# A change to a kernel

A Trainium2 kernel in raw Bass. Each change is traced through the code before it is run; then its result is given, and at the end why.

## The inputs

From the reference program:

~~~python
kernel_name = 'mk_sandwich_d1_jaxref_r8_9dc564'
~~~

The reference program's inputs, by name, type and shape:

~~~text
L0_attn_x: float32 [8, 256, 128]
L0_attn_W_qkv: float32 [128, 384]
L0_attn_b_qkv: float32 [384]
L0_attn_W_out: float32 [128, 128]
L0_attn_b_out: float32 [128]
L0_attn_rel_bias: float32 [257, 16]
L0_ffn_w1_w: float32 [512, 128]
L0_ffn_w1_s: float32 [512]
L0_ffn_w2_w: float32 [512, 128]
L0_ffn_w2_s: float32 [512]
L0_ffn_h1_w: float32 [512, 512]
L0_ffn_h1_s: float32 [512]
L0_ffn_h2_w: float32 [512, 512]
L0_ffn_h2_s: float32 [512]
L0_ffn_w3_w: float32 [128, 512]
L0_ffn_w3_s: float32 [128]
~~~

## The kernel

This version passes the check below. Parts that the changes do not touch are left out, as marked.

~~~python
import concourse.bass as bass
from concourse import mybir
from contextlib import ExitStack
F32 = mybir.dt.float32
F32R = mybir.dt.float32r
I32 = mybir.dt.int32
AX = mybir.AxisListType
ALU = mybir.AluOpType
ACT = mybir.ActivationFunctionType
B, S, D = 8, 256, 128
H, DK = 16, 8
HID = 512
# ... lines 13 to 21 left out
CH = 512
NCH = TOK // CH
TPC = CH // P
BPC = CH // S
NK = HID // P
PAIRS = H // 2
GROUPS = H // 4
# ... lines 29 to 33 left out
RANGES = 2
RPAIRS = PAIRS // RANGES
# ... lines 36 to 41 left out
UNITS = ((0, 2), (2, 2), (4, 4), (8, 4), (12, 4))
# ... lines 43 to 45 left out
BY_PE = (7,)
BY_DVE = (2, 5)
LAST_BY_DVE = (1, 2, 4, 5, 6)
LOW_AT_SLOT = {2 * s + k: 2 * i + k for i, s in enumerate(BY_PE) for k in range(2)}
# ... lines 50 to 60 left out
def build(nc, x, wq, wk, wv, bqk, brows, bv, wo, bo, ext, w1, s1, w2, s2, h1, h1s, h2, h2s, w3, w3s,
          ident_in, out):
    ctx = ExitStack()
    with ctx:
        def sb(name, shape, dt=F32):
            return ctx.enter_context(nc.sbuf_tensor(name, shape, dt))
        def sem(name):
            return ctx.enter_context(nc.semaphore(name))
        ident = sb("ident", [P, P])
        identr = sb("identr", [P, P], F32R)
        wq_sb = sb("wq_sb", [P, D])
        wk_sb = sb("wk_sb", [P, D])
        wv_sb = sb("wv_sb", [P, D])
        wo_sb = sb("wo_sb", [P, D])
        bq_sb = sb("bq_sb", [P, 2])
# ... lines 76 to 84 left out
        mhalf = sb("mhalf", [P, TPC])
        table_loaded = sb("table_loaded", [P, 1])
# ... lines 87 to 103 left out
        rows_at = lo_at + 2 * len(BY_PE) * WIN
        room = sb("room", [P, max(rows_at + 4 * PAIRS * S, 2 * NK * CH * SLOTS)], F32R)
        table_hi = room[:, hi_at:lo_at].rearrange("p (h c) -> p h c", h=H)
        table_lo = room[:, lo_at:rows_at].rearrange("p (h c) -> p h c", h=2 * len(BY_PE))
# ... lines 108 to 112 left out
        mx = sb("mx", [P, RANGES, TPB, 2, RPAIRS])
        mrow = sb("mrow", [2 * RPAIRS, RANGES, S], F32R)
        zeros = sb("zeros", [2 * PAIRS, S], F32R)
        ones = sb("ones", [2 * PAIRS, S], F32R)
        blank = sb("blank", [P, P], F32R)
# ... lines 118 to 120 left out
        oT = sb("oT", [P, 2, GROUPS, S])
# ... lines 122 to 132 left out
        gate = raw[:, :, :].rearrange("p h c -> p (h c)")[:, 0:2 * CH].rearrange("p (a n) -> p a n", a=2)
# ... lines 134 to 137 left out
        pv = ctx.enter_context(nc.psum_tensor("pv", [P, 512], F32))
        misc = ctx.enter_context(nc.psum_tensor("misc", [P, 512], F32))
        bank = [place[0][:, 0, :], place[0][:, 1, :], place[1][:, 0, :], place[1][:, 1, :],
                place[2][:, 0, :], place[2][:, 1, :], pv[:, :], misc[:, :]]
        TBANK, QBANK, KBANK, VBANK = (7, 7, 6, 7, 7), (None, 5, 6, 7, 7), (None, 4, 7, 7, 7), (6, 6, 6, 7, 7)
        T_AT, V_AT = (0, S, 0, 0, 0), (0, S, 0, 0, 0)
        GBANK = ((0, 1), (2, 3))
        A1_BANK = ((4, 5, 6, 0), (1, 2, 3, 4), (6, 4, 5, 0), (1, 2, 3, 6))
        A2_BANK = ((5, 6, 0, 1), (2, 3, 4, 5), (4, 5, 0, 1), (2, 3, 6, 4))
        Y3_BANK, BACK_BANK = (5, 0), (1, 2)
        def max_tile(i):
            return place[1 + i % 2 if i < PAIRS else i % 3]
        def score_tile(i):
            return place[i % 3]
        SHARED = PAIRS - 2
        q_dram = nc.dram_tensor("q_parts", (2, P, TOK), F32, kind="Internal").ap()
# ... lines 154 to 160 stand in the diff
        raw_in = [sem(f"raw_in{s}") for s in range(PAIRS)]
        scales_in = sem("scales_in")
        ffn_w_in = [sem(f"ffn_w_in{i}") for i in range(5)]
        const_set = sem("const_set")
        blank_set = sem("blank_set")
        bq_scaled = sem("bq_scaled")
        identr_set = sem("identr_set")
        ones_set = sem("ones_set")
        extra_in = sem("extra_in")
# ... lines 170 to 173 left out
        row_zeros = sem("row_zeros")
        row_w_set = [sem(f"row_w_set{i}") for i in range(2)]
# ... lines 176 to 186 left out
        xT_set = sem("xT_set")
# ... lines 188 to 195 left out
        rows_in = [[sem(f"rows_in{r}{p}") for p in range(2)] for r in range(RANGES)]
        mrow_in = [sem(f"mrow_in{r}") for r in range(RANGES)]
# ... lines 198 to 200 left out
        mrow_set = sem("mrow_set")
# ... lines 202 to 205 left out
        pv_ready = sem("pv_ready")
        oT_set = sem("oT_set")
# ... lines 208 to 253 left out
            return ffn_parts[:, slot, 0, k, :], ffn_parts[:, slot, 1, k, :]
        LAST = NCH - 1
        ZERO_DMAS = 2
        MROW_DMAS = 2
        PARTS_OUT = 4 * 16
        SECOND_DMAS = 8
        ROW_DMAS = 8
        POST_MOMENTS = 2 * NU
        scale = float(1.0 / DK ** 0.5)
# ... lines 263 to 275 stand in the diff
            if 2 <= i < PAIRS:
                eng.wait_ge(ms_read, i - 1)
            elif i == PAIRS:
                eng.wait_ge(ms_read, PAIRS)
            elif i > PAIRS:
                eng.wait_ge(exp_done, i - PAIRS)
        def wait_score_place(eng, i):
            if i == 0:
                eng.wait_ge(rows_set, 2 * PAIRS)
            elif i == 1:
                eng.wait_ge(ms_read, PAIRS - 1)
            elif i + SHARED < B * PAIRS:
# ... lines 288 to 296 stand in the diff
                copy(to, src).then_inc(row_w_set[i], 1)
        def load_table(eng, s):
            eng.dma_start(raw[:, 2 * s:2 * s + 2, :],
                          bass.AP(tensor=ext.tensor, offset=2 * s * EXT,
                                  ap=[[1, P], [EXT, 2], [1, WIN]])).then_inc(raw_in[s], 16)
        def send_mrow(eng, b, r):
            eng.wait_ge(mrow_set, b * RANGES + r + 1)
            for half in range(2):
                to = 64 * half + KROWS
                eng.dma_start(q_rows[to:to + 1, b % 2, r * RPAIRS:(r + 1) * RPAIRS, :].bitcast(F32),
                              mrow[half * RPAIRS:(half + 1) * RPAIRS, r, :].bitcast(F32)).then_inc(mrow_in[r], 16)
        @block.sync
        def _(sp):
            xv = x.rearrange("(t p) d -> p t d", p=P)
            def load_x(u):
                first, tiles = UNITS[u]
                sp.dma_start(xs[:, first:first + tiles, :], xv[:, first:first + tiles, :]).then_inc(x_in[u], 16)
            load_x(0)
            sp.dma_start(ident[:, :], ident_in).then_inc(ident_loaded, 16)
            load_x(1)
            load_table(sp, 0)
            load_x(2)
            load_table(sp, 1)
            load_table(sp, 2)
            sp.wait_ge(ones_set, 2)
            for half in range(2):
                to = 64 * half + KROWS
                for rows, src in ((q_rows, zeros), (k_rows, ones)):
                    sp.dma_start(rows[to:to + 1, 1, :, :].bitcast(F32), src[0:PAIRS, :].bitcast(F32)).then_inc(extra_in, 16)
# ... lines 326 to 332 stand in the diff
                sp.dma_start(bass.AP(tensor=dram.tensor, offset=dram.offset + first * plane,
                                     ap=[[row, P], [step * plane, 2], [1, src.shape[-1]]]),
                             bass.AP(tensor=src.tensor, offset=src.offset,
                                     ap=[[at, P], [0, 2], [1, src.shape[-1]]])).then_inc(done, 16)
            def store_parts(u):
                first, tiles = UNITS[u]
                tok = slice(first * P, (first + tiles) * P)
                for i, dram in enumerate((q_dram, k_dram)):
                    sp.wait_ge(qk_hi_set, (u - 1) * 2 + i + 1)
                    hi = qk_hi[u][:, i, :].bitcast(F32)
                    if i == 0:
                        sp.dma_start(dram[0, :, tok], hi).then_inc(parts_out[u], 16)
                    else:
                        store_twice(dram[:, :, tok], 0, 2, hi, parts_out[u])
                    sp.wait_ge(qk_lo_set, (u - 1) * 2 + i + 1)
                    sp.dma_start(dram[1, :, tok], qk_lo[u][:, i, :].bitcast(F32)).then_inc(parts_out[u], 16)
            def row_dmas(b, first, pairs, done):
                for half in range(2):
                    for rows, dram, second in ((q_rows, q_dram, 0), (k_rows, k_dram, 1)):
                        for n in range(2):
                            to = 64 * half + n * 2 * DK
                            src = bass.AP(tensor=dram.tensor,
                                          offset=n * second * P * TOK + (half * HALF + first) * TOK + b * S,
                                          ap=[[H * TOK, 2 * DK], [TOK, pairs], [1, S]])
                            sp.dma_start(rows[to:to + 2 * DK, b % 2, first:first + pairs, :].bitcast(F32),
                                         src).then_inc(done, 16)
            def load_rows(b, r):
                if b % BPC == 0 and r == 0:
                    sp.wait_ge(parts_out[UNIT_OF[b]], PARTS_OUT)
                for half in range(2):
                    to = 64 * half + KROWS
                    sp.dma_start(q_rows[to:to + 1, b % 2, r * RPAIRS:(r + 1) * RPAIRS, :].bitcast(F32),
# ... lines 365 to 380 stand in the diff
                        sp.dma_start(dst, src).then_inc(scales_in, 16)
                if 1 <= b <= len(matrices):
                    at, src = matrices[b - 1]
                    sp.dma_start(w_lo[:, at:at + src.shape[-1]], src).then_inc(ffn_w_in[b - 1], 16)
                if b + 2 < B:
                    sp.wait_ge(st_ready, b * PAIRS + RPAIRS)
                    load_rows(b + 2, 0)
                if b == 0:
                    for dst, src in ((wo_sb[:, :], wo), (bo_bc[:, :], bo.broadcast_to((P, D)))):
                        sp.dma_start(dst, src).then_inc(out_w_in, 16)
                    store_parts(3)
                if b + 1 < B:
                    send_mrow(sp, b + 1, 0)
                if b == 3:
                    store_parts(4)
                if b + 2 < B:
                    sp.wait_ge(st_ready, b * PAIRS + PAIRS)
                    load_rows(b + 2, 1)
            ov = out.rearrange("(t p) d -> p t d", p=P)
            for c in range(NCH + 1):
                first, tiles = (c * TPC, TPC) if c < LAST else (LAST * TPC + (c - LAST) * TPB, TPB)
                sp.wait_ge(out_set, c + 1)
                sp.dma_start(ov[:, first:first + tiles, :], xs[:, first:first + tiles, :]).then_inc(out_done, 16)
            sp.wait_ge(out_done, (NCH + 1) * 16)
        @block.gpsimd
        def _(pool):
            nc.gpsimd.memset(mhalf[:, :], -0.5).then_inc(const_set, 1)
            nc.gpsimd.memset(zeros[:, :].bitcast(F32), 0.0).then_inc(ones_set, 1)
            nc.gpsimd.memset(ones[:, :].bitcast(F32), 1.0).then_inc(ones_set, 1)
            nc.gpsimd.memset(row_w, 0.0).then_inc(row_zeros, 1)
            nc.gpsimd.memset(vx[:, :, :, DK:VC], 1.0).then_inc(const_set, 1)
            pool.wait_ge(const_set, 2)
            def inv_std(n, width, at=0):
                pool.wait_ge(var_set, n)
                nc.gpsimd.tensor_tensor(rstd[:, at:at + width], mv[:, at:at + width, 1], mhalf[:, 0:width],
                                        ALU.pow).then_inc(rstd_set, 1)
            def x_inv_std(u):
                inv_std(u + 1, UNITS[u][1], UNITS[u][0])
            def table_high(s):
                pool.wait_ge(raw_in[s], 16)
# ... lines 421 to 439 stand in the diff
                if piece * WPIECE < 4 * CH:
                    pool.wait_ge(parts_out[3], PARTS_OUT)
                elif piece * WPIECE < 8 * CH:
                    pool.wait_ge(parts_out[4], PARTS_OUT)
                if piece == 0:
                    pool.wait_ge(xnT_ready, NU)
                    nc.gpsimd.memset(w_low_all_0, 1.0).then_inc(w_low_all_0_set, 1)
                if piece + 1 == WPIECES:
# ... lines 448 to 461 left out
                nc.gpsimd.tensor_tensor(w_low_all_0, w_low_all_0, is_0 if last else is_0.bitcast(F32),
                                        ALU.mult).then_inc(w_low_all_0_set, 1)
            for b in range(B):
# ... lines 465 to 467 left out
                for piece in SPLIT_AT[b]:
# ... lines 469 to 488 left out
        def _(dve):
            nc.vector.memset(blank[:, :].bitcast(F32), 0.0).then_inc(blank_set, 1)
            def moments(src, tiles, base, at=0):
                for t in range(tiles):
                    last = nc.vector.bn_stats(stats[:, t, :], src(t))
# ... lines 494 to 501 left out
            def normalize(dst, src, t, at=0):
                return nc.vector.tensor_scalar(dst, src, mv[:, at + t, 0:1], rstd[:, at + t:at + t + 1],
                                               ALU.subtract, ALU.mult)
            def x_moments(u):
                first, tiles = UNITS[u]
                dve.wait_ge(x_in[u], 16)
                moments(lambda t: xs[:, first + t, :], tiles, u * 2, first)
            def x_normalize(u):
                first, tiles = UNITS[u]
                dve.wait_ge(rstd_set, u + 1)
                if u >= 3:
                    dve.wait_ge(xnT_ready, 2 if u == 3 else 4)
                for t in range(tiles):
                    last = normalize(x_norm[u][:, t, :], xs[:, first + t, :], t, first)
                last.then_inc(xn_set, 1)
            def q_and_k_low(u, i):
                dve.wait_ge(qk_hi_set, (u - 1) * 2 + (i + 1))
                src = bank[(QBANK, KBANK)[i][u]][:, 0:UNITS[u][1] * P].rearrange("p (b n) -> p b n", n=S)
                nc.vector.scalar_tensor_tensor(
                    out=qk_lo[u][:, i, :].rearrange("p (b n) -> p b n", n=S),
                    in0=reverse_rows(src) if i == 0 else src, scalar=bq_sb[:, i:i + 1],
                    in1=qk_hi[u][:, i, :].bitcast(F32).rearrange("p (b n) -> p b n", n=S),
                    op0=ALU.add, op1=ALU.subtract).then_inc(qk_lo_set, 1)
            def keep_v(u):
                first, tiles = UNITS[u]
                dve.wait_ge(v_ready, u + 1)
                if u == 0:
                    dve.wait_ge(const_set, 2)
                    dve.wait_ge(bv_in, 16)
                nc.vector.tensor_tensor(
                    vx[:, first:first + tiles, :, 0:DK],
                    bank[VBANK[u]][:, V_AT[u]:V_AT[u] + tiles * P].rearrange("p (t h d) -> p t h d", t=tiles, h=H),
# ... lines 534 to 546 stand in the diff
            dve.wait_ge(brows_scaled, 1)
# ... lines 548 to 562 stand in the diff
                    mx[:, s // RPAIRS, :, :, s % RPAIRS].rearrange("p i k -> p k i"),
                    max_tile(b * PAIRS + s)[:, :, :].rearrange("p k (i n) -> p k i n", i=TPB),
                    AX.X, ALU.max, negate=True).then_inc(ms_read, 1)
            def write_bias(i):
                wait_score_place(dve, i)
                nc.vector.tensor_copy(score_tile(i)[:, :, :].rearrange("p k (j n) -> p k j n", j=2),
                                      pair_windows(raw[:, :, :], i % PAIRS)).then_inc(bias_set_dve, 1)
            base = POST_MOMENTS
            def weigh(b, it):
# ... lines 572 to 576 left out
                nc.vector.tensor_tensor(
                    on[:, it, :].rearrange("p (h d) -> p h d", h=H), heads[:, :, 0:DK],
                    rsum[:, :].rearrange("p (h o) -> p h o", o=1).broadcast_to((P, H, DK)),
                    ALU.mult).then_inc(on_set, 1)
# ... lines 581 to 602 left out
                    dve.wait_ge(zT_ready, b)
                for t in range(TPB):
                    last = normalize(z[:, t, :], xs[:, b * TPB + t, :], t)
                last.then_inc(z_set, 1)
            def z_low(b):
                dve.wait_ge(z_hi_set, b + 1)
                tok = slice(b * S, (b + 1) * S)
                nc.vector.tensor_tensor(z_parts[:, 1, tok], misc[:, 0:S], z_parts[:, 0, tok].bitcast(F32),
                                        ALU.subtract).then_inc(z_lo_set, 1)
# ... lines 612 to 625 stand in the diff
                dve.wait_ge(w_low_top_set, 1)
                nc.vector.tensor_scalar(w_low_top[:, :], w_low_top[:, :], 0.0, None,
                                        ALU.is_equal).then_inc(w_low_top_set, 1)
            def any_low():
                dve.wait_ge(w_low_row, 1)
                nc.vector.tensor_reduce(w_low_any[:, :], misc[0:1, 0:P], AX.X, ALU.max).then_inc(w_low_any_set, 1)
            for b in range(B):
                for s in range(PAIRS):
                    if b + 1 < B:
# ... lines 635 to 641 left out
                    if b == 0:
                        if s in (2, 3):
                            q_and_k_low(3, s - 2)
                        if s == 4:
                            keep_v(3)
                        if s == 6:
                            x_moments(4)
                        if s == 7:
                            x_normalize(4)
                    if b > 0:
# ... lines 652 to 661 left out
                        if s == 6:
                            second_norm(b - 1)
                            if b in (2, 3):
                                q_and_k_low(4, b - 2)
# ... lines 666 to 678 left out
            def gate_product(c, k):
# ... lines 680 to 684 left out
                nc.vector.scalar_tensor_tensor(
                    out=act_f[:, G_HALF[c], k, :], in0=bank[GBANK[k % 2][1]], scalar=hs[:, 1, k:k + 1],
                    in1=gate[:, k % 2, :], op0=ALU.mult, op1=ALU.mult).then_inc(gate_set, 1)
# ... lines 688 to 760 left out
            last_moments(1)
            last_norm(1)
            layer_low(3, 1, (0, 1, 2))
            last_moments(2)
            layer_low(3, 1, (3,))
            last_norm(2)
            for half in range(2):
                end_moments(half)
            for half in range(2):
# ... lines 770 to 777 stand in the diff
            act.wait_ge(const_set, 1)
            nc.scalar.activation(table_loaded[:, :], mhalf[:, 0:1], ACT.Exp)
            def keep_xT(u):
                act.wait_ge(xnT_ready, u + 1)
                if u == 4:
                    act.wait_ge(v_ready, 4)
                nc.scalar.copy(xT_of[u], bank[TBANK[u]][:, T_AT[u]:T_AT[u] + UNITS[u][1] * P]).then_inc(xT_set, 1)
            def q_and_k_high(u, i):
                act.wait_ge((q_ready, k_ready)[i], u)
                src = bank[(QBANK, KBANK)[i][u]][:, 0:UNITS[u][1] * P].rearrange("p (b n) -> p b n", n=S)
                nc.scalar.activation(qk_hi[u][:, i, :].rearrange("p (b n) -> p b n", n=S),
                                     reverse_rows(src) if i == 0 else src, ACT.Identity,
                                     bias=bq_sb[:, i:i + 1]).then_inc(qk_hi_set, 1)
            def row_bank(s, i):
                return bank[s % 2][:, i * S:(i + 1) * S]
            def take(s):
                act.wait_ge(row_ready, s + 1)
                if s > 1:
                    act.wait_ge(row_less, s - 1)
                for i in range(2):
                    nc.scalar.activation(taken[s % 2][:, i, :], row_bank(s, i), ACT.Identity,
                                         scale=brows_sb[:, i, PAIRS:PAIRS + 1],
                                         bias=low_bias[:, i, s:s + 1]).then_inc(taken_set, 1)
            def keep_rows(s):
                act.wait_ge(row_less, s + 1)
                for i, rows in enumerate((q_rows, k_rows)):
# ... lines 804 to 809 stand in the diff
            take(0)
            keep_xT(1)
            take(1)
            keep_rows(0)
            act.wait_ge(bq_scaled, 2)
# ... lines 815 to 833 stand in the diff
                if not (b == 0 and s < PRING):
                    act.wait_ge(pv_ready, b * GROUPS + ((s - PRING) // 2 + 1))
                nc.scalar.activation(probs[:, s % PRING, :, :, :].rearrange("p k j n -> p (k j n)"),
                                     score_tile(b * PAIRS + s)[:, :, :].rearrange("p k n -> p (k n)"),
                                     ACT.Exp).then_inc(exp_done, 1)
            def write_bias(i):
                wait_score_place(act, i)
                nc.scalar.copy(score_tile(i)[:, :, :].rearrange("p k (j n) -> p k j n", j=2),
                               pair_windows(raw[:, :, :], i % PAIRS)).then_inc(bias_set, 1)
            def keep_weighted(b, g):
                act.wait_ge(pv_ready, b * GROUPS + (g + 1))
                nc.scalar.copy(oT[:, b % 2, g, :], reverse(pv[:, 0:S])).then_inc(oT_set, 1)
            def keep_onT(b):
                act.wait_ge(onT_ready, b + 1)
                nc.scalar.copy(onT[:, :], misc[:, 0:S]).then_inc(onT_set, 1)
            def keep_zT(b):
                act.wait_ge(zT_ready, b + 1)
                nc.scalar.copy(z_parts[:, 0, b * S:(b + 1) * S], misc[:, 0:S]).then_inc(z_hi_set, 1)
            write_bias(0)
            for b in range(B):
                for s in range(PAIRS):
                    ahead = b * PAIRS + s + 1
                    if ahead < B * PAIRS and ahead % PAIRS in by_act(ahead // PAIRS):
                        write_bias(ahead)
                    probabilities(b, s)
                    if s == 0:
# ... lines 860 to 867 stand in the diff
                        if s in (2, 3):
                            q_and_k_high(3, s - 2)
                    if s == 3 and b > 0:
                        keep_onT(b - 1)
                    if s == 5 and b + 1 < B:
                        minus_max(b + 1, 0)
                    if s >= 2 and s % 2 == 0:
                        keep_weighted(b, s // 2 - 1)
                    if s == 6:
                        if b == 1:
                            keep_xT(4)
                        if b in (2, 3):
                            q_and_k_high(4, b - 2)
                    if s == 7 and b > 0 and b + 1 < B:
                        if b == 1:
# ... lines 883 to 890 stand in the diff
                act.wait_ge(up_ready, n + 1)
                if n >= 2:
                    act.wait_ge(gate_set, n - 1)
                nc.scalar.activation(gate[:, k % 2, :], bank[GBANK[k % 2][0]], ACT.Silu,
                                     scale=hs[:, 0, k:k + 1]).then_inc(silu_done, 1)
            def gate_high(c, k):
                act.wait_ge(gate_set, c * NK + (k + 1))
                nc.scalar.copy(parts_of(G_SLOT[c], k)[0], act_f[:, G_HALF[c], k, :]).then_inc(g_hi_act, 1)
            def layer(c, i, outputs=range(NK)):
# ... lines 900 to 902 left out
                for k in outputs:
# ... lines 904 to 911 left out
                    nc.scalar.activation(tile, bank[at[c][k]], ACT.Gelu, scale=hs[:, 2 + i, k:k + 1]).then_inc(done, 1)
                    act.wait_ge(done, c * NK + (k + 1))
                    nc.scalar.copy(parts_of(slot[c], k)[0], tile).then_inc(hi_set, 1)
# ... lines 915 to 917 left out
            def keep_y3(c, first=False):
# ... lines 919 to 921 left out
                nc.scalar.copy(xn[:, :, :].rearrange("p t d -> p (t d)"), bank[7]).then_inc(y3_set, 1)
# ... lines 923 to 926 left out
            def table_ahead(function):
                nc.scalar.activation(table_loaded[:, :], mhalf[:, 0:1], function)
# ... lines 929 to 943 left out
            table_ahead(ACT.Silu)
# ... lines 945 to 966 left out
        def _(pe):
            mm = nc.tensor.matmul
            def stream(o, weights, columns, count):
                for _ in range(count):
                    mm(o[:, 0:2 * P], weights[:, :], windows(columns[:, :], 0, 0, 2, P), start=True, stop=True,
                       skip_group_check=True)
            def x_T(u):
                pe.wait_ge(xn_set, u + 1)
                for t in range(UNITS[u][1]):
                    at = T_AT[u] + t * P
                    last = nc.tensor.transpose(bank[TBANK[u]][:, at:at + P], x_norm[u][:, t, :], ident[:, :])
                last.then_inc(xnT_ready, 1)
            def q_and_k(u, i):
                w, ready = ((wq_sb, q_ready), (wk_sb, k_ready))[i]
                mm(bank[(QBANK, KBANK)[i][u]][:, 0:UNITS[u][1] * P], w[:, :], xT_of[u], start=True,
                   stop=True).then_inc(ready, 1)
            def v(u):
                for t in range(UNITS[u][1]):
                    at = V_AT[u] + t * P
                    last = mm(bank[VBANK[u]][:, at:at + P], xT_of[u][:, t * P:(t + 1) * P], wv_sb[:, :],
                              start=True, stop=True)
                last.then_inc(v_ready, 1)
            pe.wait_ge(blank_set, 1)
            stream(bank[3], blank, blank, 28)
            pe.wait_ge(ident_loaded, 16)
            x_T(0)
            stream(bank[5], blank, blank, 3)
            def row_products(s):
# ... lines 995 to 1002 stand in the diff
            def row_lows(s):
                pe.wait_ge(taken_set, 2 * s + 2)
                mm(bank[s % 2].rearrange("p (a n) -> p a n", a=2), minus_ident[:, :], taken[s % 2], start=False,
                   stop=True, skip_group_check=True).then_inc(row_less, 1)
            pe.wait_ge(xT_set, 1)
            row_products(0)
            x_T(1)
            pe.wait_ge(minus_set, 1)
            row_products(1)
            row_lows(0)
            pe.wait_ge(xT_set, 2)
            q_and_k(1, 0)
            q_and_k(1, 1)
# ... lines 1016 to 1049 left out
            def scores(b, s):
                if s % RPAIRS == 0:
                    pe.wait_ge(mrow_in[s // RPAIRS], (b + 1) * MROW_DMAS * 16)
                tile = score_tile(b * PAIRS + s)
                if s in BY_PE:
                    wait_score_place(pe, b * PAIRS + s)
                elif s in by_dve(b):
                    pe.wait_ge(bias_set_dve, biases_by(by_dve, b, s))
                else:
                    pe.wait_ge(bias_set, biases_by(by_act, b, s))
                for j in range(2):
                    for half in range(2):
                        last = mm(tile[:, half, j * S:(j + 1) * S],
                                  rows(k_rows, b, half, s)[:, j * P:(j + 1) * P], rows(q_rows, b, half, s),
                                  start=(s in BY_PE and j == 0), stop=False, skip_group_check=True)
                if s not in BY_PE:
                    last.then_inc(st_ready, 1)
            def score_bias(b, s):
                if b == 0:
                    pe.wait_ge(table_lo_set, BY_PE.index(s) + 1)
                for half in range(2):
                    for part in (table_hi[:, 2 * s + half, :], table_lo[:, LOW_AT_SLOT[2 * s + half], :]):
                        last = mm(score_tile(b * PAIRS + s)[:, half, :], identr[:, :], windows(part, 0, P, 2, S),
# ... lines 1073 to 1083 stand in the diff
                                  probs[:, (2 * g + r // 2) % PRING, r % 2, j, :], start=(j == 0), stop=(j == 1))
                last.then_inc(pv_ready, 1)
            def back(b, it):
                if it == 0:
                    pe.wait_ge(oT_set, b * GROUPS + GROUPS)
                else:
                    pe.wait_ge(on_set, b * TPB + it)
                for g in range(GROUPS):
                    last = nc.tensor.transpose(misc[:, g * P:(g + 1) * P], oT[:, b % 2, g, it * P:(it + 1) * P],
# ... lines 1093 to 1111 left out
            for s in range(PAIRS):
# ... lines 1113 to 1120 left out
                if s == 3:
                    pe.wait_ge(v_set, 2)
                    x_T(2)
                if s == 4:
                    pe.wait_ge(xT_set, 3)
                    maxima_T(0, 0)
                    q_and_k(2, 0)
                if s == 6:
                    pe.wait_ge(mrow_set, 1)
                    q_and_k(2, 1)
            pe.wait_ge(qk_lo_set, 3)
            v(2)
# ... lines 1133 to 1144 stand in the diff
                        if b > 1:
                            pe.wait_ge(z_lo_set, b - 1)
                        if b == 0:
                            pe.wait_ge(qk_lo_set, 4)
                        maxima_T(b, 1)
                    else:
                        if s % 2 == 0:
                            weighted(b, s // 2 - 1)
                    if b > 0:
                        if s == 1:
                            pe.wait_ge(mrow_set, b * RANGES + 2)
# ... lines 1156 to 1160 left out
                        if s == 4:
# ... lines 1162 to 1164 left out
                            if not more:
# ... lines 1166 to 1169 left out
                    if b == 0:
                        if s == 1:
                            pe.wait_ge(mrow_set, 2)
                            x_T(3)
                        if s == 2:
                            pe.wait_ge(xT_set, 4)
                            q_and_k(3, 0)
                        if s == 3:
                            pe.wait_ge(qk_lo_set, 5)
                            q_and_k(3, 1)
# ... lines 1180 to 1195 stand in the diff
                        else:
                            pe.wait_ge(y_read, b)
                        maxima_T(b + 1, 0)
                    if s == 7 and b > 0 and more:
                        if b == 1:
                            pe.wait_ge(xT_set, 5)
                        elif b in (2, 3):
                            pe.wait_ge(qk_lo_set, 5 + b)
                        elif b == 4:
                            pe.wait_ge(v_set, 5)
                        else:
                            pe.wait_ge(mrow_set, b * RANGES + 3)
                        norm_T(b - 1)
            weighted(B - 1, GROUPS - 1)
            def product(o, weight, x, exact, first=True, last=True):
                hi, lo = x
                w = w_hi[:, weight]
                mm(o, w, hi, start=first, stop=False)
                done = mm(o, w, lo, start=False, stop=last and exact)
                if not exact:
                    mm(o, w_lo[:, weight], hi.bitcast(F32), start=False, stop=False)
                    done = mm(o, w_lo[:, weight], lo.bitcast(F32), start=False, stop=last)
                return done
            def columns(at, j, k, width):
                return slice(at + j * width + k * P, at + j * width + (k + 1) * P)
            def gate(c, k, exact):
                zc = [z_parts[:, a, c * CH:(c + 1) * CH] for a in range(2)]
                if c == 3 and k < 2:
                    pe.wait_ge(a2_set, (4, 6)[k])
                elif c * NK + k >= 2:
                    pe.wait_ge(gate_set, c * NK + k - 1)
                product(bank[GBANK[k % 2][0]], columns(W1, 0, k, HID), zc, exact)
                product(bank[GBANK[k % 2][1]], columns(W2, 0, k, HID), zc, exact).then_inc(up_ready, 1)
# ... lines 1229 to 1279 left out
            def last_tokens_back(half):
                pe.wait_ge(a2_set, 2 * NK + 4 + half)
                pe.wait_ge(last_y3T_set[half], 1)
                for t in range(TPB):
                    at = half * S + t * P
                    last = nc.tensor.transpose(bank[BACK_BANK[half]][:, t * P:(t + 1) * P], xT[:, at:at + P],
                                               ident[:, :])
                last.then_inc(last_back[half], 1)
            def whole(layer, c, exact, outputs=range(NK)):
# ... lines 1289 to 1295 stand in the diff
                gate(1, 2, exact)
                layer1(0, 0, exact)
                pe.wait_ge(z_lo_set, B - 1)
                back(B - 1, 0)
                gate(1, 3, exact)
                gate(2, 0, exact)
                layer1(0, 1, exact)
                back(B - 1, 1)
                whole(gate, 2, exact, (1, 2))
                layer1(0, 2, exact)
                gate(2, 3, exact)
                heads_T(B - 1)
                layer1(0, 3, exact)
                whole(layer1, 1, exact, (0, 1))
                project(B - 1)
                whole(layer1, 1, exact, (2, 3))
                whole(layer2, 0, exact)
# ... lines 1313 to 1315 left out
                whole(layer2, 1, exact, (1, 2, 3))
# ... lines 1317 to 1319 left out
                whole(gate, 3, exact, (0, 1))
                layer1(2, 0, exact)
                tokens_back(0)
                whole(gate, 3, exact, (2, 3))
                whole(layer1, 2, exact, (1, 2, 3))
                layer3(1, exact)
                whole(layer1, 3, exact)
                whole(layer2, 2, exact, (0, 1))
                tokens_back(1)
                whole(layer2, 2, exact, (2, 3))
                whole(layer2, 3, exact, (0, 1))
                layer3(2, exact)
                whole(layer2, 3, exact, (2,))
                tokens_back(2)
                whole(layer2, 3, exact, (3,))
# ... lines 1335 to 1346 left out
def kernel(**inputs):
# ... lines 1348 to 1365 left out
        for half in range(2):
# ... lines 1367 to 1372 left out
    arrays = {
        "x": a["attn_x"].reshape(TOK, D),
        "wq": by_dim(w[:, 0:D]), "wk": by_dim(w[:, D:2 * D]), "wv": by_slot(w[:, 2 * D:3 * D]),
        "bqk": np.concatenate([by_dim(bqkv[None, 0:D]).T, by_dim(bqkv[None, D:2 * D]).T], axis=1),
# ... lines 1377 to 1392 left out
~~~

## The check

Each version is built for the chip and then run in the instruction-level simulator with its race detector on. The run must end, and the outputs must be finite and agree with the reference within bounds. A version can fail by a data race, a semaphore race, a deadlock, NaN or inf, wrong values, a read of memory that it has not written, or a refusal by the build. The simulator fills memory that was never written with NaN and refuses most reads of bytes that still belong to an earlier tile.

## Change 1, to the kernel above

~~~diff
--- before.py
+++ after.py
@@ -154,7 +154,7 @@
         k_dram = nc.dram_tensor("k_parts", (3, P, TOK), F32, kind="Internal").ap()
         x_in = [sem(f"x_in{u}") for u in range(NU)]
         ident_loaded = sem("ident_loaded")
-        qk_w_in = sem("qk_w_in")
+        qk_w_in = [sem(f"qk_w_in{i}") for i in range(3)]
         wv_in = sem("wv_in")
         bv_in = sem("bv_in")
         out_w_in = sem("out_w_in")
@@ -263,13 +263,14 @@
         def matrix_of(piece):
             return sum(piece * WPIECE >= at for at in (W2, W_H1, W_H2, W3))
         WPIECES = WCOLS // WPIECE
-        SPLIT_AT = ((), (0,), (1,), (2, 3), (4, 5, 6, 7), (8, 9, 10), (), ())
+        SPLIT_AT = ((), (0,), (1,), (2, 3), (4, 5, 6), (7, 8, 9), (10,), ())
         def wait_gate_low(eng, c, k):
             eng.wait_ge((g_lo_pool, g_lo_dve)[k % 2], c * (NK // 2) + k // 2 + 1)
         def by_dve(b):
             return BY_DVE if b + 1 < B else LAST_BY_DVE
         def by_act(b):
             return tuple(s for s in range(PAIRS) if s not in BY_PE + by_dve(b))
+        BLANKS = (2, 2, 2, 6, 6)
         def biases_by(by, b, s):
             return sum(len(by(n)) for n in range(b)) + sum(i <= s for i in by(b))
         def wait_max_place(eng, i):
@@ -288,9 +289,9 @@
                 eng.wait_ge(ms_read, i + SHARED + 1)
             else:
                 eng.wait_ge(exp_done, i - 2)
-        def spread_weights(copy, i):
+        def spread_weights(copy, i, halves=range(2)):
             weights = (wq_sb, wk_sb)[i][:, :]
-            for half in range(2):
+            for half in halves:
                 src = bass.AP(tensor=weights.tensor, offset=weights.offset + half * PAIRS,
                               ap=[list(weights.ap[0]), [1, PAIRS], [0, PARTS], [H, DK]])
                 to = row_w[:, i, :, 64 * half:64 * half + KROWS].rearrange("p s (a d) -> p s a d", a=PARTS)
@@ -326,7 +327,8 @@
             load_table(sp, 3)
             load_table(sp, 4)
             load_x(3)
-            load_table(sp, 5)
+            for s in range(5, PAIRS):
+                load_table(sp, s)
             def store_twice(dram, first, step, src, done):
                 plane, row = dram.ap[0][0], dram.ap[1][0]
                 at = src.ap[0][0]
@@ -365,16 +367,14 @@
                                  zeros[0:RPAIRS, :].bitcast(F32)).then_inc(rows_in[r][b % 2], 16)
                 row_dmas(b, r * RPAIRS, RPAIRS, rows_in[r][b % 2])
             store_parts(1)
-            load_table(sp, 6)
             sp.wait_ge(parts_out[1], PARTS_OUT)
             row_dmas(1, 0, PAIRS, second_rows_in)
-            load_table(sp, 7)
             load_x(4)
+            send_mrow(sp, 0, 0)
             store_parts(2)
             matrices = ((W1, w1), (W2, w2), (W_H1, h1), (W_H2, h2), (W3, w3))
             for b in range(B):
-                if b > 0:
-                    send_mrow(sp, b, 1)
+                send_mrow(sp, b, 1)
                 if b == 1:
                     for dst, src in ((hs[:, 0, :], s1), (hs[:, 1, :], s2), (hs[:, 2, :], h1s), (hs[:, 3, :], h2s),
                                      (w3s_sb[:, :], w3s)):
@@ -421,19 +421,20 @@
                 nc.gpsimd.tensor_copy(table_hi[:, 2 * s:2 * s + 2, :],
                                       raw[:, 2 * s:2 * s + 2, :]).then_inc(table_hi_pool, 1)
             x_inv_std(0)
-            pool.wait_ge(qk_w_in, 48)
+            pool.wait_ge(qk_w_in[1], 16)
             pool.wait_ge(row_zeros, 1)
             spread_weights(nc.gpsimd.tensor_copy, 1)
             x_inv_std(1)
             x_inv_std(2)
             for s in range(PAIRS):
                 table_high(s)
+                if s == 5:
+                    x_inv_std(3)
             for i, s in enumerate(BY_PE):
                 pool.wait_ge(table_hi_pool, s + 1)
                 nc.gpsimd.tensor_tensor(table_lo[:, 2 * i:2 * i + 2, :], raw[:, 2 * s:2 * s + 2, :],
                                         table_hi[:, 2 * s:2 * s + 2, :].bitcast(F32),
                                         ALU.subtract).then_inc(table_lo_set, 1)
-            x_inv_std(3)
             x_inv_std(4)
             def split_weights(piece):
                 pool.wait_ge(ffn_w_in[matrix_of(piece)], 16)
@@ -534,13 +535,13 @@
                     bv_bc[:, :].rearrange("p (o h d) -> p o h d", o=1, h=H).broadcast_to((P, tiles, H, DK)),
                     ALU.add).then_inc(v_set, 1)
             x_moments(0)
-            dve.wait_ge(qk_w_in, 48)
+            dve.wait_ge(qk_w_in[0], 16)
             nc.vector.tensor_scalar(wq_sb[:, :], wq_sb[:, :], scale, None, ALU.mult).then_inc(bq_scaled, 1)
-            nc.vector.tensor_scalar(bq_sb[:, 0:1], bq_sb[:, 0:1], scale, None, ALU.mult).then_inc(bq_scaled, 1)
+            x_moments(1)
+            x_normalize(0)
             dve.wait_ge(row_zeros, 1)
             dve.wait_ge(bq_scaled, 1)
-            spread_weights(nc.vector.tensor_copy, 0)
-            x_normalize(0)
+            spread_weights(nc.vector.tensor_copy, 0, (0,))
             dve.wait_ge(brows_in, 16)
             nc.vector.tensor_scalar(brows_sb[:, 0, 0:PAIRS], brows_sb[:, 0, 0:PAIRS], scale, None,
                                     ALU.mult).then_inc(brows_scaled, 1)
@@ -548,15 +549,15 @@
             nc.vector.tensor_tensor(low_bias[:, :, :], brows_sb[:, :, 0:PAIRS],
                                     brows_sb[:, :, PAIRS:PAIRS + 1].broadcast_to((P, 2, PAIRS)),
                                     ALU.mult).then_inc(low_bias_set, 1)
-            x_moments(1)
+            x_normalize(1)
             dve.wait_ge(ident_loaded, 16)
             nc.vector.tensor_scalar(minus_ident[:, :], ident[:, :], -1.0, None, ALU.mult).then_inc(minus_set, 1)
+            dve.wait_ge(qk_w_in[2], 16)
+            nc.vector.tensor_scalar(bq_sb[:, 0:1], bq_sb[:, 0:1], scale, None, ALU.mult).then_inc(bq_scaled, 1)
             nc.vector.tensor_copy(identr[:, :], ident[:, :]).then_inc(identr_set, 1)
-            x_normalize(1)
             x_moments(2)
             q_and_k_low(1, 0)
             q_and_k_low(1, 1)
-            x_normalize(2)
             def maxima(b, s):
                 dve.wait_ge(ms_ready, b * PAIRS + s + 1)
                 nc.vector.tensor_reduce(
@@ -612,14 +613,18 @@
             for s in range(PAIRS):
                 maxima(0, s)
                 if s == 0:
+                    x_normalize(2)
                     keep_v(0)
                 if s == 1:
                     keep_v(1)
-                if s in (4, 5):
-                    q_and_k_low(2, s - 4)
+                if s == 2:
+                    x_moments(3)
+                if s == 3:
+                    x_normalize(3)
+                if s == 6:
+                    q_and_k_low(2, 0)
+            q_and_k_low(2, 1)
             keep_v(2)
-            x_moments(3)
-            x_normalize(3)
             def largest_low():
                 dve.wait_ge(w_low_all_0_set, WPIECES + 1)
                 nc.vector.tensor_reduce(w_low_top[:, :], w_low_all_0, AX.X, ALU.min).then_inc(w_low_top_set, 1)
@@ -770,8 +775,8 @@
                 end_norm(half)
         @block.scalar
         def _(act):
-            for dst, src in ((wq_sb, wq), (wk_sb, wk), (bq_sb, bqk)):
-                act.dma_start(dst[:, :], src).then_inc(qk_w_in, 16)
+            for i, (dst, src) in enumerate(((wq_sb, wq), (wk_sb, wk), (bq_sb, bqk))):
+                act.dma_start(dst[:, :], src).then_inc(qk_w_in[i], 16)
             act.dma_start(brows_sb[:, :, :].rearrange("p a s -> p (a s)"), brows).then_inc(brows_in, 16)
             act.dma_start(wv_sb[:, :], wv).then_inc(wv_in, 16)
             act.dma_start(bv_bc[:, :], bv.broadcast_to((P, D))).then_inc(bv_in, 16)
@@ -804,6 +809,9 @@
                     src = row_bank(s, i)
                     nc.scalar.activation(rows[:, 0, s, :], reverse(src) if i == 0 else src, ACT.Identity,
                                          bias=brows_sb[:, i, s:s + 1]).then_inc(rows_set, 1)
+            act.wait_ge(row_zeros, 1)
+            act.wait_ge(bq_scaled, 1)
+            spread_weights(nc.scalar.copy, 0, (1,))
             keep_xT(0)
             act.wait_ge(brows_scaled, 1)
             act.wait_ge(low_bias_set, 1)
@@ -815,19 +823,21 @@
             q_and_k_high(1, 0)
             q_and_k_high(1, 1)
             keep_rows(1)
-            for s in range(2, PAIRS):
+            for s in range(2, PAIRS - 2):
                 take(s)
                 keep_rows(s)
-                if s == 5:
-                    keep_xT(2)
             def minus_max(b, r):
                 act.wait_ge(mT_ready, b * RANGES + r + 1)
                 if b > 0:
                     act.wait_ge(mrow_in[r], b * MROW_DMAS * 16)
                 nc.scalar.copy(mrow[:, r, :], misc[0:2 * RPAIRS, 0:S]).then_inc(mrow_set, 1)
+            keep_xT(2)
+            take(PAIRS - 2)
+            minus_max(0, 0)
+            keep_rows(PAIRS - 2)
+            take(PAIRS - 1)
             q_and_k_high(2, 0)
-            minus_max(0, 0)
-            send_mrow(act, 0, 0)
+            keep_rows(PAIRS - 1)
             q_and_k_high(2, 1)
             def probabilities(b, s):
                 act.wait_ge(st_ready, b * PAIRS + (s + 1))
@@ -860,8 +870,6 @@
                         if b > 0:
                             keep_weighted(b - 1, GROUPS - 1)
                         minus_max(b, 1)
-                        if b == 0:
-                            send_mrow(act, 0, 1)
                     if b == 0:
                         if s == 1:
                             keep_xT(3)
@@ -883,8 +891,8 @@
                             for u in range(1, 3):
                                 act.wait_ge(parts_out[u], PARTS_OUT)
                         keep_zT(b - 1)
+            nc.scalar.activation(table_loaded[:, :], mhalf[:, 0:1], ACT.Silu)
             keep_weighted(B - 1, GROUPS - 1)
-            nc.scalar.activation(table_loaded[:, :], mhalf[:, 0:1], ACT.Silu)
             act.wait_ge(scales_in, 80)
             def gate_silu(c, k):
                 n = c * NK + k
@@ -995,8 +1003,7 @@
                 if s > 1:
                     pe.wait_ge(rows_set, 2 * (s - 1))
                 for i in range(2):
-                    if s == 0:
-                        pe.wait_ge(row_w_set[i], 2)
+                    pe.wait_ge(row_w_set[i], 2)
                     last = mm(bank[s % 2][:, i * S:(i + 1) * S], row_w[:, i, s, :], xT_of[0], start=(i == 0), stop=False,
                               skip_group_check=True)
                 last.then_inc(row_ready, 1)
@@ -1073,11 +1080,13 @@
                                   start=False, stop=True, skip_group_check=True)
                 last.then_inc(st_ready, 1)
             def weighted(b, g):
+                if b * GROUPS + g > 0:
+                    pe.wait_ge(oT_set, b * GROUPS + g)
+                if b + 1 == B:
+                    stream(pv, blank, blank, BLANKS[g])
                 pe.wait_ge(exp_done, b * PAIRS + (2 * g + 2))
                 if g == 0:
                     pe.wait_ge(v_set, max(UNIT_OF[b] + 1, 3))
-                if b * GROUPS + g > 0:
-                    pe.wait_ge(oT_set, b * GROUPS + g)
                 for j in range(2):
                     for r in range(4):
                         last = mm(pv[32 * r:32 * r + VC, 0:S], vx[:, b * TPB + j, 4 * g + r, :],
@@ -1133,12 +1142,26 @@
             for b in range(B):
                 more = b + 1 < B
                 for s in range(PAIRS):
-                    scores(b, s)
+                    if more or s not in BY_PE:
+                        scores(b, s)
+                    if s == 6 and 1 <= b <= 4:
+                        pe.wait_ge(mrow_set, b * RANGES + 3)
+                        if b == 1:
+                            x_T(4)
+                        if b == 2:
+                            pe.wait_ge(xT_set, 5)
+                        if b in (2, 3):
+                            q_and_k(4, b - 2)
+                        if b == 4:
+                            v(4)
                     if more:
                         max_scores(b + 1, s)
                         max_bias(b + 1, s)
-                    if s in BY_PE:
+                    if s in BY_PE and more:
                         score_bias(b, s)
+                    if s + 1 in BY_PE and not more:
+                        scores(b, s + 1)
+                        score_bias(b, s + 1)
                     if s == 0:
                         if b > 0:
                             weighted(b - 1, GROUPS - 1)
@@ -1180,16 +1203,6 @@
                         if s == 4:
                             pe.wait_ge(qk_lo_set, 6)
                             v(3)
-                    if s == 6 and 1 <= b <= 4:
-                        pe.wait_ge(mrow_set, b * RANGES + 3)
-                        if b == 1:
-                            x_T(4)
-                        if b == 2:
-                            pe.wait_ge(xT_set, 5)
-                        if b in (2, 3):
-                            q_and_k(4, b - 2)
-                        if b == 4:
-                            v(4)
                     if s == 5 and more:
                         if b == 0:
                             pe.wait_ge(v_set, 4)
@@ -1289,7 +1302,10 @@
                 for k in outputs:
                     layer(c, k, exact)
             def ffn(exact):
-                whole(gate, 0, exact, (0, 1, 2))
+                whole(gate, 0, exact, (0, 1))
+                pe.wait_ge(oT_set, B * GROUPS)
+                stream(pv, blank, blank, BLANKS[GROUPS])
+                gate(0, 2, exact)
                 norm_T(B - 2)
                 gate(0, 3, exact)
                 whole(gate, 1, exact, (0, 1))
~~~

### Trace

1. Hunks in order.
- `qk_w_in` becomes three semaphores.
- `SPLIT_AT` moves pieces 7 and 10 later; `BLANKS` added.
- `spread_weights` takes `halves`; `row_w`, `row_w_set`.
- SP: tables 6 and 7 load earlier; `send_mrow(0,0)` and `(0,1)` move from ACT to SP.
- Pool: waits `qk_w_in[1]`; `x_inv_std(3)` moves after `table_high(5)`.
- DVE prologue reordered (`stats`, `mv`, `bq_scaled`); `x_normalize(2)`, `x_moments(3)`, `x_normalize(3)` move into the `maxima(0, s)` loop; `q_and_k_low(2, ·)` later.
- ACT: spreads half 1 of wq; prologue tail reordered; Silu dummy earlier.
- PE: `row_w_set` waited on every s; `weighted` gains blank streams into `pv`; the unit-4 block moves ahead of `max_scores(b+1, 6)`; last batch issues `scores(7, 7)` at s = 6; `ffn` streams into `pv`.

2. `qk_w_in[i]`: one DMA each, 16. DVE waits [0] before scaling wq and [2] before scaling `bq_sb`; Pool waits [1]. ACT reads `bq_sb` after `bq_scaled` 2, which follows [2]. PE reads `wk_sb` after `row_w_set[1]` 2, which follows [1]. Covered.

3. `row_w_set[0]` now gets one increment from DVE and one from ACT. Can the wait be met by a partial set? The printed wait is `pe.wait_ge(row_w_set[i], 2)`, the total, so both are needed. ACT waits `row_zeros` 1 and `bq_scaled` 1 first. `scalar.copy` with partition plus three free dims, SBUF to SBUF, is a legal operand; the dtype of `row_w` is left out.

4. `bq_scaled`: wq scaling is still increment 1, bq scaling increment 2, both on DVE. The bq scaling follows `x_normalize(1)`, which needs `rstd_set` 2 from Pool, which needs `var_set` 2 from `x_moments(1)`, now earlier. No link to ACT's later work, so no cycle.

5. `stats` reuse: `x_moments(1)` now follows `x_moments(0)` with only the wq scaling between. Does `bn_stats` overwrite `stats[:, 0:2]` before the aggregation of unit 0 has read it? Before, `x_normalize(0)` waited `rstd_set` 1 in between. The body of `moments` (lines 494 to 501) is left out; `base = u * 2` points to two counted steps per call. Not decidable. For `x_moments(3)`, `x_normalize(2)` with `rstd_set` 3 stands before it.

6. `x_normalize(3)` at s == 3 waits `rstd_set` 4 and `xnT_ready` 2. Pool gives `rstd_set` 4 after `table_high(5)` (`raw_in[5]`, plain load) and `var_set` 4 from `x_moments(3)` at s == 2. The `rstd_set` order stays 0..4. PE's first maxima need `table_high` up to 5, which Pool issues before that wait. `xnT_ready` 2 is `x_T(1)`, long before. `x_normalize(2)` at s == 0 feeds `x_T(2)` at PE s == 3 through `xn_set` 3.

7. Prologue cycle test, PE against ACT. ACT order: `keep_rows(5)`, `keep_xT(2)`, `take(6)`, `minus_max(0,0)`, `keep_rows(6)`, `take(7)`, `q_and_k_high(2,0)`, `keep_rows(7)`, `q_and_k_high(2,1)`. PE at s == 4 waits `xT_set` 3, so ACT must pass `keep_rows(5)` first; that held before too, so `row_lows(5)` precedes that point in PE order. `take(6)` needs `row_ready` 7, `minus_max(0,0)` needs `mT_ready` 1 (s == 4). PE at s == 6 waits `mrow_set` 1: before, ACT passed `keep_rows(7)` ahead of it, so every row product and `row_lows(7)` sits before that wait, and none of them needs ACT work later than `take(7)`. `row_lows(7)` needs `take(7)`, which follows `minus_max(0,0)` and `keep_rows(6)`, all reachable. Lines 1113 to 1120 are left out, but the old order bounds them.

8. Banks there: `q_and_k(2,0)` writes bank 6 after `xT_set` 3; `q_and_k(2,1)` writes bank 7 after `mrow_set` 1; `v(2)` writes bank 6 after `qk_lo_set` 3. DVE `q_and_k_low(2,0)` after `maxima(0,6)` needs `qk_hi_set` 3; `v(2)` comes after the loop. `q_and_k_low(2,1)` after `maxima(0,7)` gives 4, waited at b == 0 before `maxima_T(0,1)`. Same counts as before.

9. SP `send_mrow(sp, 0, 0)` waits `mrow_set` 1 after `parts_out[1]`; neither depends on later SP work. It writes `q_rows[to, 0, 0:4]`, rows that `keep_rows(s)` also writes over all partitions. Before, it followed `keep_rows(7)` on ACT. Is `keep_rows(0..3)` complete now? `minus_max(0,0)` comes later on ACT and its increment fires on completion. More firmly, `row_products(s)` waits `rows_set` 2(s−1), and `maxima_T(0,0)` follows the maxima of pairs 0 to 3, whose matmuls read those rows; `mT_ready` 1 carries that. `keep_rows(6)` and `(7)` touch pairs 6 and 7, disjoint.

10. `send_mrow(sp, 0, 1)` waits `mrow_set` 2, after `store_parts(2)`, which waits `qk_lo_set` 4. `maxima_T(0,1)` already needs that count. PE needs `mrow_in[1]` 32 at `scores(0,4)`. `mrow_in[r]` counts: each later send follows `minus_max`'s wait on `b * 32`, so two sends never overlap. Tables 6 and 7 have their own semaphores and no wait to lose.

11. Unit-4 block: writes bank 7 after `mrow_set` 2b+3 (b = 1: 5, b = 4: 11), from `minus_max(b+1, 0)` at ACT s == 5, needing `st_ready` 8b+6 and `maxima_T(b+1,0)` at PE s == 5. Both precede. `max_scores(b+1, 6)` uses `place`, not `misc`. No bank-7 access lies between the old and new position at s == 6.

12. Last batch: `scores(7,7)`, i = 63, `place[0]`, waits `exp_done` 61 (exp of i = 60, same tile). `st_ready` order stays 63 then 64. `weighted(7,2)` now follows; ACT's `probabilities(7,7)` waits `pv_ready` for `weighted(7,1)`, and `weighted(7,2)` needs `exp_done` 62 only. `mrow_in[1]` was waited at s = 4. No cycle.

13. Streams into `pv`: columns 0:256, all partitions, `start=True`. In `weighted(7, g)` they follow `oT_set` 28+g, ACT's copy out of the previous group: g = 0: 28, g = 3: 31. `oT_set` 31 comes from `keep_weighted(7,2)` at ACT s == 6, needing only `pv_ready` 31. Could an earlier wait block? It was waited in the same function before. The group's j == 0 matmuls then restart each quadrant and overwrite. Partitions beyond `VC` get zeros, finite. Other users of bank 6 in batch 7: units end at 4, in bank 7.

14. `ffn` stream waits `oT_set` 32. `keep_weighted(7,3)` precedes ACT's `gate_silu` calls and needs `weighted(7,3)`, issued before `ffn`. Next bank-6 writer is `layer1(0,2)` (`A1_BANK[0][2] = 6`), later on PE; the Trainium skill, TensorE: Matmul & The Clock Gate, states matmuls complete in program order. `BLANKS[4]` exists.

15. `SPLIT_AT`: pieces 0..10 stay in order, 11 in all; piece 10 at b = 6. Its wait for `ffn_w_in` is met earlier. Consumer placement (`largest_low`) is left out, so a cycle there cannot be tested. The Silu dummy writes `table_loaded` after many ACT instructions, as before.

16. Weighing: no printed line gives a certain fault. Open points are `stats` reuse (step 5) and the late piece 10 (step 15), both decided in omitted lines. The riskiest new access is the stream into `pv`, closed by `pe.wait_ge(oT_set, b * GROUPS + g)` and `pe.wait_ge(oT_set, B * GROUPS)`. The forecast is a pass, with a data race the likeliest alternative.

Verdict before the run: it passes the check (chance of passing: 66 in 100).

### Result

The version passed the check. It also gave the right result on a Trainium2 chip.

## Why change 1 passed

A near version failed with a data race:

~~~text
PsumBankConflict: PSUM bank conflict (core 0): PE WRITE(pv) and the earlier Activation READ(pv) both use PSUM bank 6, partitions 0-31, and nothing orders them: the earlier instruction is Activation instruction #210 and engine PE is only synchronized with Activation instructions through #209.
Prior Instruction I-1820 : ACT TensorCopy wait:S[pv_ready]>=30 out=[dt.float32@oT_set+1280:[[2048, 128], [1, 256]]] in=[dt.float32@pv_set+255:[[512, 128], [-1, 256]]]  update:S[oT_set]++1
[cut]
~~~

From that version to this one:

~~~diff
--- before.py
+++ after.py
@@ -271,4 +271,5 @@
         def by_act(b):
             return tuple(s for s in range(PAIRS) if s not in BY_PE + by_dve(b))
+        BLANKS = (2, 2, 2, 6, 6)
         def biases_by(by, b, s):
             return sum(len(by(n)) for n in range(b)) + sum(i <= s for i in by(b))
@@ -1080,9 +1081,11 @@
                 last.then_inc(st_ready, 1)
             def weighted(b, g):
+                if b * GROUPS + g > 0:
+                    pe.wait_ge(oT_set, b * GROUPS + g)
+                if b + 1 == B:
+                    stream(pv, blank, blank, BLANKS[g])
                 pe.wait_ge(exp_done, b * PAIRS + (2 * g + 2))
                 if g == 0:
                     pe.wait_ge(v_set, max(UNIT_OF[b] + 1, 3))
-                if b * GROUPS + g > 0:
-                    pe.wait_ge(oT_set, b * GROUPS + g)
                 for j in range(2):
                     for r in range(4):
@@ -1160,5 +1163,4 @@
                         scores(b, s + 1)
                         score_bias(b, s + 1)
-                        stream(pv[:, S:2 * S], blank, blank, 2)
                     if s == 0:
                         if b > 0:
@@ -1218,5 +1220,4 @@
                             pe.wait_ge(mrow_set, b * RANGES + 3)
                         norm_T(b - 1)
-            stream(pv[:, S:2 * S], blank, blank, 8)
             weighted(B - 1, GROUPS - 1)
             def product(o, weight, x, exact, first=True, last=True):
@@ -1303,5 +1304,6 @@
             def ffn(exact):
                 whole(gate, 0, exact, (0, 1))
-                stream(pv[:, S:2 * S], blank, blank, 6)
+                pe.wait_ge(oT_set, B * GROUPS)
+                stream(pv, blank, blank, BLANKS[GROUPS])
                 gate(0, 2, exact)
                 norm_T(B - 2)
~~~

The exposed place is the new blank matmul streams into `pv`, which is PSUM bank 6, while ScalarE's `keep_weighted` copies the previous group out of that bank. The Trainium skill (PSUM — Partial Sum Buffer) states the deciding rule: two engines on one bank and quadrant collide even on disjoint columns, so the guard goes by bank, not by address.

In `weighted`, `pe.wait_ge(oT_set, b * GROUPS + g)` now stands ahead of `stream(pv, blank, blank, BLANKS[g])`: 28 to 31 in the last batch. In `ffn`, `pe.wait_ge(oT_set, B * GROUPS)` waits for 32. Each value is the count of the last copy out of `pv` before the stream.

The near version streamed into `pv[:, S:2 * S]`, columns the copy does not read, outside those waits. Its message names the reader: the copy with `wait:S[pv_ready]>=30`, which is `keep_weighted(7, 1)` (7·4 + 2), raising `oT_set` to 30. The writer's line is cut, but the other two streams stand after the wait for `oT_set` 30 in `weighted(7, 2)`, which leaves `stream(pv[:, S:2 * S], blank, blank, 2)`, issued at s = 6 after `score_bias(7, 7)` and before `weighted(7, 2)`. PE had then waited for `oT_set` 29 only, in `weighted(7, 1)`; the wait for 30 came afterwards. Whether the near version's other two streams conflict is not run.

The trace in hindsight. Steps 13 and 14 decided it: they placed every stream behind its `oT_set` wait, with 28, 31 and 32 correct. Step 13 did not state the bank rule; in this version the streams write columns 0:256, which the copy reads, so the waits are needed by address as well.

Step 10, "each later send follows `minus_max`'s wait on `b * 32`, so two sends never overlap": `load_rows` also writes the `64 * half + KROWS` rows, but on `rows_in`, so the claim holds for `mrow_in`. Step 12 is false in saying that `weighted(7,2)` "needs `exp_done` 62 only": it also waits `oT_set` 30. That count comes from `keep_weighted(7, 1)` at ACT s == 4, before `probabilities(7, 7)`, so the step's conclusion of no cycle stands.

Steps 3, 5, 7, 11, 12 and 15, among others, rested on left-out lines (step 11 on the body of `max_scores`, step 12 on the value of `PRING`), step 7 also on the old order. The simulator pass settles the `stats` reuse of step 5 and the late piece 10 of step 15 for the check; the chip run gave right values.

To carry over. When filler matmuls are added into a PSUM tensor that ScalarE or VectorE also reads, check that PE's wait for the latest read of that bank stands before them, with the count worked out for that loop trip. Unused columns of the same bank and quadrant give no protection.
